# A change to a kernel

A Trainium2 kernel in Tile for eight cores. Each change is traced through the code before it is run; then its result is given, and at the end why.

## The inputs

From the reference program:

~~~python
kernel_name = 'mk_seq_postln_d1_jaxref_r8_c61703'
_drawn_inputs = setup_float32
def setup_float32(seed: int=0):
    np.random.seed(seed)
    _w = jnp.asarray
    def _L0_attn_setup():
        import jax, jax.numpy as jnp
        import numpy as np
        D_MODEL = 256
        N_HEADS = 16
        HEAD_DIM = D_MODEL // N_HEADS
        ROPE_THETA = 10000.0
        BATCH = 2
        SEQ_LEN = 256
        def _apply_rope(x):
            S = x.shape[2]
            inv_freq = 1.0 / ROPE_THETA ** (jnp.arange(0, HEAD_DIM, 2, dtype=jnp.float32) / HEAD_DIM)
            t = jnp.arange(S, dtype=jnp.float32)
            freqs = jnp.outer(t, inv_freq)
            cos = jnp.cos(freqs)
            sin = jnp.sin(freqs)
            x1 = x[..., 0::2]
            x2 = x[..., 1::2]
            rot = jnp.stack([x1 * cos - x2 * sin, x1 * sin + x2 * cos], axis=-1)
            return rot.reshape(x.shape)
        key = jax.random.key(0)
        ks = jax.random.split(key, 5)
        scale = 1.0 / np.sqrt(D_MODEL)
        x = jax.random.normal(ks[0], (BATCH, SEQ_LEN, D_MODEL), dtype=jnp.float32)
        Wq = jax.random.normal(ks[1], (D_MODEL, D_MODEL), dtype=jnp.float32) * scale
        Wk = jax.random.normal(ks[2], (D_MODEL, D_MODEL), dtype=jnp.float32) * scale
        Wv = jax.random.normal(ks[3], (D_MODEL, D_MODEL), dtype=jnp.float32) * scale
        Wo = jax.random.normal(ks[4], (D_MODEL, D_MODEL), dtype=jnp.float32) * scale
        return {'x': x, 'Wq': Wq, 'Wk': Wk, 'Wv': Wv, 'Wo': Wo}
    _L0_attn_in = _L0_attn_setup()
    def _L0_ffn_setup():
        import jax, jax.numpy as jnp
        import numpy as np
        def _sparsify_2to4(h):
            B, S, I = h.shape
            g = h.reshape(B, S, I // 4, 4)
            a = jnp.abs(g)
            _, idx = jax.lax.top_k(a, 2)
            pos = jnp.arange(4)
            mask = (pos == idx[..., 0:1]) | (pos == idx[..., 1:2])
            return (g * mask.astype(g.dtype)).reshape(B, S, I)
        key = jax.random.key(0)
        k1, k2, k3, k4 = jax.random.split(key, 4)
        B, S, H, I = (4, 256, 256, 1024)
        x = jax.random.normal(k1, (B, S, H), dtype=jnp.float32)
        w_gate = jax.random.normal(k2, (H, I), dtype=jnp.float32) / np.sqrt(H)
        w_up = jax.random.normal(k3, (H, I), dtype=jnp.float32) / np.sqrt(H)
        w_down = jax.random.normal(k4, (I, H), dtype=jnp.float32) / np.sqrt(I)
        return {'x': x, 'w_gate': w_gate, 'w_up': w_up, 'w_down': w_down}
    _L0_ffn_in = _L0_ffn_setup()
    _d = {'L0_attn_x': _L0_attn_in['x'], 'L0_attn_Wq': _L0_attn_in['Wq'], 'L0_attn_Wk': _L0_attn_in['Wk'], 'L0_attn_Wv': _L0_attn_in['Wv'], 'L0_attn_Wo': _L0_attn_in['Wo'], 'L0_ffn_w_gate': _L0_ffn_in['w_gate'], 'L0_ffn_w_up': _L0_ffn_in['w_up'], 'L0_ffn_w_down': _L0_ffn_in['w_down']}
    _x0 = _d['L0_attn_x']
    _d['L0_attn_x'] = jax.random.normal(jax.random.fold_in(jax.random.key(0), 1), (8, 512, 256), dtype=_x0.dtype)
    del _x0
    return _d
def setup_float32(seed=0):
    import zlib
    import numpy as np
    out = dict(_drawn_inputs(seed))
    spreads = {}
    factors = {}
    for name, (base, spread) in spreads.items():
        noise = np.random.default_rng([zlib.crc32(name.encode()), seed]).standard_normal(out[name].shape)
        drawn = base * np.exp(spread * noise) if base else spread * noise
        out[name] = jnp.asarray(drawn.astype(out[name].dtype))
    for name, factor in factors.items():
        out[name] = (out[name] * factor).astype(out[name].dtype)
    return out
def setup_inputs():
    return {k: jnp.asarray(v).astype(jnp.bfloat16) for k, v in setup_float32(0).items()}
~~~

## The kernel

This version passes the check below.

~~~python
import ml_dtypes
import numpy as np
import concourse.bass as bass
from concourse import mybir
from concourse.libnrt import CoreAddress, get_dma_mask_from_physical, logical_to_physical_core_id
BF = mybir.dt.bfloat16
F32 = mybir.dt.float32
ALU = mybir.AluOpType
ACT = mybir.ActivationFunctionType
S, D, NH, HD, I = 512, 256, 16, 16, 1024
NB = 4
def input_shard_spec():
    return {"L0_attn_x": (("core_a", "core_b", "hbm"), None, None)}
def _tables():
    inv = 1.0 / 10000.0 ** (np.arange(0, HD, 2, dtype=np.float64) / HD)
    ang = np.arange(S, dtype=np.float64)[None, :] * inv[:, None]
    cos = np.repeat(np.cos(ang), 2, axis=0)
    sin = np.repeat(np.sin(ang), 2, axis=0)
    rope = np.tile(np.concatenate([cos, sin], 0), (4, 1))
    d = np.zeros((32, 32))
    for j in range(8):
        e, o = 2 * j, 2 * j + 1
        ke = [(e, 1.0), (16 + o, -1.0)]
        ko = [(16 + e, 1.0), (o, 1.0)]
        for src, v in ke:
            d[src, e] += v
            d[src, 16 + o] -= v
        for src, v in ko:
            d[src, o] += v
            d[src, 16 + e] += v
    dd = np.zeros((128, 128))
    for h in range(4):
        dd[32 * h : 32 * h + 32, 32 * h : 32 * h + 32] = d
    return np.concatenate([np.eye(128), dd, rope], 1).astype(ml_dtypes.bfloat16)
def kernel(tc, ins, outs):
    nc = tc.nc
    x, out = ins["L0_attn_x"], outs[0]
    P = 128
    import contextlib
    with contextlib.ExitStack() as st:
        cst = st.enter_context(tc.sbuf_pool(name="cst", bufs=1))
        wk = st.enter_context(tc.sbuf_pool(name="wk", bufs=4))
        pp = st.enter_context(tc.sbuf_pool(name="pp", bufs=1))
        pS = st.enter_context(tc.psum_pool(name="pS", bufs=2))
        pG = st.enter_context(tc.psum_pool(name="pG", bufs=1))
        tab = nc.inline_tensor(_tables(), name="tabs")
        consts = cst.tile([P, 768], BF, name="consts")
        ident, dmat, rope = consts[:, 0:128], consts[:, 128:256], consts[:, 256:768]
        xs = cst.tile([P, NB, D], BF, name="xs")
        wq = cst.tile([P, 2, D], BF, name="wq")
        wkk = cst.tile([P, 2, D], BF, name="wkk")
        wv = cst.tile([P, 2, D], BF, name="wv")
        wo = cst.tile([P, 2, D], BF, name="wo")
        wg = cst.tile([P, 2, I], BF, name="wg")
        wu = cst.tile([P, 2, I], BF, name="wu")
        wd = cst.tile([P, 2, 4, D], BF, name="wd")
        def rows(nm):
            return ins["L0_" + nm][:, :].rearrange("(b p) d -> p b d", p=P)
        nc.sync.dma_start(consts[:, 0:256], tab[:, 0:256])
        nc.scalar.dma_start(xs[:], x[0].rearrange("(b p) d -> p b d", p=P))
        nc.sync.dma_start(wkk[:], rows("attn_Wk"))
        nc.scalar.dma_start(wq[:], rows("attn_Wq"))
        nc.sync.dma_start(consts[:, 256:768], tab[:, 256:768])
        nc.sync.dma_start(wv[:], rows("attn_Wv"))
        nc.sync.dma_start(wo[:], rows("attn_Wo"))
        nc.sync.dma_start(wg[:], rows("ffn_w_gate"))
        nc.sync.dma_start(wu[:], rows("ffn_w_up"))
        nc.sync.dma_start(wd[:], ins["L0_ffn_w_down"][:, :].rearrange("(a j r) h -> j a r h", j=P, r=4))
        vaug = cst.tile([P, NB, NH, HD + 1], BF, name="vaug")
        qm = cst.tile([P, 4, 4, S], BF, name="qm")
        U32 = mybir.dt.uint32
        nc.vector.memset(qm[:, :, :, 0:P].bitcast(U32), 0)
        nc.vector.memset(qm[:, :, :, P:S].bitcast(U32), 0)
        nc.gpsimd.memset(vaug[:, :, :, HD : HD + 1], 1.0)
        kd = cst.tile([P, 4, S], BF, name="kd")
        mhalf = cst.tile([P, 1], F32, name="mhalf")
        nc.gpsimd.memset(mhalf[:], -0.5)
        xT = cst.tile([P, 2, S], BF, name="xT")
        wqT = cst.tile([P, 2, 2 * D], BF, name="wqT")
        wkT = cst.tile([P, 2, 2 * D], BF, name="wkT")
        wvT = cst.tile([P, 2, D], BF, name="wvT")
        woT = cst.tile([P, 2, D], BF, name="woT")
        def copy(eng, o, i):
            if eng is nc.scalar:
                eng.copy(o, i)
            else:
                eng.tensor_copy(o, i)
        def transpose_w(dst, src, blks, eng):
            n = len(blks)
            ps = pS.tile([P, 2, n * P], BF, name="tps", tag="s")
            for k, b in enumerate(blks):
                for ib in range(2):
                    nc.tensor.transpose(ps[:, ib, k * P : (k + 1) * P], src[:, b, ib * P : (ib + 1) * P], ident)
            if dst.shape[2] == 2 * n * P:
                for ib in range(2):
                    o4 = dst[:, ib].rearrange("p (h t r) -> p h t r", t=2, r=HD)
                    i4 = ps[:, ib].rearrange("p (h r) -> p h r", r=HD).unsqueeze(2).to_broadcast([P, NH, 2, HD])
                    copy(nc.scalar if ib else nc.vector, o4, i4)
            else:
                copy(eng, dst, ps[:])
        transpose_w(xT[:, :, 0:P], xs, [0], nc.vector)
        transpose_w(wkT, wkk, [0, 1], None)
        transpose_w(wqT, wq, [0, 1], None)
        ropeb = rope.rearrange("p (b q) -> p b q", b=NB)
        def proj0():
            sl = slice(0, P)
            rp = ropeb[:, 0:1, :].to_broadcast([P, 4, P])
            kps = pS.tile([P, 4, P], F32, name="kps", tag="s")
            for g in range(4):
                for ib in range(2):
                    nc.tensor.matmul(kps[:, g, :], wkT[:, ib, g * P : (g + 1) * P], xT[:, ib, sl], start=ib == 0, stop=ib == 1)
            kx = wk.tile([P, 4, P], BF, name="kx")
            nc.vector.tensor_mul(kx[:], kps[:], rp)
            qps = pS.tile([P, 4, P], F32, name="qps", tag="s")
            for g in range(4):
                for ib in range(2):
                    nc.tensor.matmul(qps[:, g, :], wqT[:, ib, g * P : (g + 1) * P], xT[:, ib, sl], start=ib == 0, stop=ib == 1)
            kps2 = pS.tile([P, 4, P], F32, name="kps2", tag="s")
            nc.tensor.matmul(kps2[:], dmat, kx[:], start=True, stop=True)
            nc.scalar.copy(kd[:, :, sl], kps2[:])
            qx = wk.tile([P, 4, P], BF, name="qx")
            nc.vector.tensor_mul(qx[:], qps[:], rp)
            for hl in range(4):
                r = slice(32 * hl, 32 * hl + 32)
                nc.vector.tensor_copy(qm[r, :, hl, sl], qx[r, :, :])
        R = S - P
        qxr = cst.tile([P, 4, R], BF, name="qxr")
        def proj_rest(gp):
            gs = slice(2 * gp, 2 * gp + 2)
            rp = rope[:, P:S].unsqueeze(1).to_broadcast([P, 2, R])
            kps = pS.tile([P, 2, S], F32, name="kps", tag="s")
            for t in range(2):
                g = 2 * gp + t
                for ib in range(2):
                    nc.tensor.matmul(kps[:, t, 0:R], wkT[:, ib, g * P : (g + 1) * P], xT[:, ib, P:S], start=ib == 0, stop=ib == 1)
            kx = wk.tile([P, 2, R], BF, name="kxr")
            nc.vector.tensor_mul(kx[:], kps[:, :, 0:R], rp)
            qps = pS.tile([P, 2, S], F32, name="qps", tag="s")
            for t in range(2):
                g = 2 * gp + t
                for ib in range(2):
                    nc.tensor.matmul(qps[:, t, 0:R], wqT[:, ib, g * P : (g + 1) * P], xT[:, ib, P:S], start=ib == 0, stop=ib == 1)
            kps2 = pS.tile([P, 2, S], F32, name="kps2", tag="s")
            for t in range(2):
                nc.tensor.matmul(kps2[:, t, 0:R], dmat, kx[:, t], start=True, stop=True)
            nc.scalar.copy(kd[:, gs, P:S], kps2[:, :, 0:R])
            nc.vector.tensor_mul(qxr[:, gs], qps[:, :, 0:R], rp)
            for hl in range(4):
                r = slice(32 * hl, 32 * hl + 32)
                nc.sync.dma_start(qm[r, gs, hl, P:S], qxr[r, gs, :])
        def vproj(blk):
            sl = slice(blk * P, (blk + 1) * P)
            vps = pS.tile([P, D], F32, name="vps", tag="s")
            for ib in range(2):
                nc.tensor.matmul(vps[:], xT[:, ib, sl], wvT[:, ib, :], start=ib == 0, stop=ib == 1)
            nc.scalar.copy(vaug[:, blk, :, 0:HD], vps[:].rearrange("p (h r) -> p h r", h=NH))
        own = pp.tile([P, NB, D], BF, name="own")
        gat = pp.tile([P, NB, 8, D], BF, name="gat")
        def layernorm(ps, dst, tg):
            zb = wk.tile([P, D], BF, name="zb" + tg)
            stt = wk.tile([P, 6], F32, name="stt" + tg)
            mv = wk.tile([P, 2], F32, name="mv" + tg)
            rs = wk.tile([P, 1], F32, name="rs" + tg)
            ve = wk.tile([P, 1], F32, name="ve" + tg)
            nc.scalar.copy(zb[:], ps)
            nc.vector.bn_stats(stt[:], zb[:])
            nc.vector.bn_aggr(mv[:], stt[:])
            nc.vector.tensor_scalar_add(ve[:], mv[:, 1:2], 1e-5)
            nc.gpsimd.tensor_tensor(rs[:], ve[:], mhalf[:], ALU.pow)
            nc.vector.tensor_scalar(dst, zb[:], mv[:, 0:1], rs[:], ALU.subtract, ALU.mult)
        x1s, mids = {}, {}
        def attention(i):
            o = pG.tile([P, NH, HD + 1], F32, name="o", tag="o")
            sl = slice(i * P, (i + 1) * P)
            pairs = [(g, kb) for g in range(4) for kb in range(i + 1)]
            pts = {}
            for n in range(0, len(pairs), 2):
                two = pairs[n : n + 2]
                sp = pS.tile([P, 2, 4, P], F32, name="sp", tag="s")
                for t, (g, kb) in enumerate(two):
                    nc.tensor.matmul(sp[:, t], kd[:, g, kb * P : (kb + 1) * P], qm[:, g, :, sl], start=True, stop=True)
                pt = wk.tile([P, 2, 4, P], BF, name="pt", bufs=12)
                nc.scalar.activation(pt[:], sp[:], ACT.Exp, scale=0.25)
                for t, (g, kb) in enumerate(two):
                    if kb == i:
                        nc.gpsimd.affine_select(
                            out=pt[:, t], in_=pt[:, t], pattern=[[0, 4], [1, P]], compare_op=ALU.is_ge,
                            fill=0.0, base=0, channel_multiplier=-1,
                        )
                    pts[g, kb] = pt[:, t]
                for g, kb in two:
                    if kb == i:
                        for hl in range(4):
                            h = 4 * g + hl
                            for k2 in range(i + 1):
                                nc.tensor.matmul(o[:, h], pts[g, k2][:, hl], vaug[:, k2, h], start=k2 == 0, stop=k2 == i)
                yield
            rec = wk.tile([P, NH, 1], F32, name="rec")
            nc.vector.reciprocal(rec[:], o[:, :, HD : HD + 1])
            at = wk.tile([P, D], BF, name="at")
            nc.vector.tensor_mul(at[:].rearrange("p (h r) -> p h r", h=NH), o[:, :, 0:HD], rec[:].to_broadcast([P, NH, HD]))
            tp = pG.tile([P, 2, P], BF, name="tp", tag="o")
            for b in range(2):
                nc.tensor.transpose(tp[:, b], at[:, b * P : (b + 1) * P], ident)
            aT = wk.tile([P, 2, P], BF, name="aT")
            nc.vector.tensor_copy(aT[:], tp[:])
            z = pG.tile([P, D], F32, name="z", tag="o")
            for b in range(2):
                nc.tensor.matmul(z[:], aT[:, b], woT[:, b], start=b == 0, stop=False)
            for b in range(2):
                nc.tensor.matmul(z[:, b * P : (b + 1) * P], xT[:, b, sl], ident, start=False, stop=b == 1)
            x1 = wk.tile([P, D], BF, name="x1")
            layernorm(z[:], x1[:], "a")
            x1s[i] = x1
            yield
        def ffn(i):
            x1 = x1s[i]
            tp = pG.tile([P, 2, P], BF, name="tp2", tag="o")
            for b in range(2):
                nc.tensor.transpose(tp[:, b], x1[:, b * P : (b + 1) * P], ident)
            x1T = wk.tile([P, 2, P], BF, name="x1T")
            nc.vector.tensor_copy(x1T[:], tp[:])
            yield
            h = wk.tile([P, 2, 4, P], BF, name="h")
            for jb in range(2):
                gps = pG.tile([P, 4, P], F32, name="gps", tag="g")
                ups = pG.tile([P, 4, P], F32, name="ups", tag="u")
                for ps, w in ((gps, wg), (ups, wu)):
                    for r in range(4):
                        for b in range(2):
                            lhs = w[:, b, jb * 512 + r : (jb + 1) * 512 : 4]
                            nc.tensor.matmul(ps[:, r], lhs, x1T[:, b], start=b == 0, stop=b == 1)
                th = wk.tile([P, 4, P], BF, name="th")
                nc.scalar.activation(th[:], gps[:], ACT.Tanh, scale=0.5)
                t1 = wk.tile([P, 4, P], BF, name="t1")
                nc.vector.scalar_tensor_tensor(t1[:], th[:], 1.0, gps[:], ALU.add, ALU.mult)
                nc.vector.scalar_tensor_tensor(h[:, jb], t1[:], 0.5, ups[:], ALU.mult, ALU.mult)
                yield
            a = wk.tile([P, 2, 4, P], BF, name="a")
            c = wk.tile([P, 2, 2, P], BF, name="c")
            mm = wk.tile([P, 2, 4, P], BF, name="mm")
            wl = wk.tile([P, 2, 4, P], BF, name="wl")
            dd = wk.tile([P, 2, 1, P], BF, name="dd")
            e = wk.tile([P, 2, 2, P], BF, name="e")
            kp = wk.tile([P, 2, 4, P], BF, name="kp")
            hk = wk.tile([P, 2, 4, P], BF, name="hk")
            U16 = mybir.dt.uint16
            V = nc.vector
            V.tensor_single_scalar(a[:].bitcast(U16), h[:].bitcast(U16), 0x7FFF, ALU.bitwise_and)
            ev, od = a[:, :, 0::2], a[:, :, 1::2]
            V.tensor_tensor(mm[:, :, 0::3], ev, od, ALU.max)
            V.tensor_tensor(mm[:, :, 1:3], ev, od, ALU.min)
            V.tensor_tensor(c[:], ev, od, ALU.is_ge)
            V.tensor_tensor(wl[:, :, 0:2], mm[:, :, 0:2], mm[:, :, 2:4], ALU.is_ge)
            V.tensor_scalar(wl[:, :, 2:4], wl[:, :, 0:2], -1.0, 1.0, ALU.mult, ALU.add)
            V.tensor_sub(dd[:], wl[:, :, 0:1], wl[:, :, 1:2])
            V.tensor_mul(e[:], c[:], dd[:].to_broadcast([P, 2, 2, P]))
            V.tensor_add(kp[:, :, 0::2], wl[:, :, 1:3], e[:])
            V.tensor_sub(kp[:, :, 1::2], wl[:, :, 0::3], e[:])
            for jb in range(2):
                V.tensor_mul(hk[:, jb], kp[:, jb], h[:, jb])
            mids[i] = x1T, hk
            yield
        def down(i):
            x1T, hk = mids[i]
            z = pG.tile([P, D], F32, name="z2", tag="t")
            for jb in range(2):
                for r in range(4):
                    nc.tensor.matmul(z[:], hk[:, jb, r], wd[:, jb, r], start=jb + r == 0, stop=False)
            for b in range(2):
                nc.tensor.matmul(z[:, b * P : (b + 1) * P], x1T[:, b], ident, start=False, stop=b == 1)
            layernorm(z[:], own[:, i], "f")
        def ship(n, blks):
            lo, hi = blks[0], blks[-1] + 1
            nc.sync.dma_start(out[0, lo * P : hi * P, :].rearrange("(b p) d -> p b d", p=P), own[:, lo:hi])
            recv = cc.sems[n]
            for arm in tc.SwitchCoreId([mybir.EngineType.Pool, mybir.EngineType.SP], n=128):
                rank = arm.logical % 8
                base = arm.logical - rank
                if rank:
                    peer = logical_to_physical_core_id(base, arm.node_id_4)
                    ca = CoreAddress.from_physical(peer)
                    mask = get_dma_mask_from_physical(arm.pa.phys, peer)
                    for b in blks:
                        cc.remote_dma(gat[:, b, rank], own[:, b], remote_sem=recv, pid=ca.pnc, routing_id=ca.rid, dma_engine_mask=mask)
                else:
                    if n == 0:
                        cc.wait_entry_barrier(synchronizes=[gat[:]])
                    inc = 0
                    for r in range(1, 8):
                        m = get_dma_mask_from_physical(logical_to_physical_core_id(base + r, arm.node_id_4), arm.pa.phys)
                        inc += bin(m).count("1") * len(blks)
                    cc.wait_inc(recv, inc, acquire=[gat[:, lo:hi]])
                    for b in blks:
                        nc.sync.dma_start(out[1:8, b * P : (b + 1) * P, :].rearrange("r p d -> p r d"), gat[:, b, 1:8])
        proj0()
        transpose_w(wvT[:], wv, [0, 1], nc.scalar)
        vproj(0)
        transpose_w(xT[:, :, P:S], xs, [1, 2, 3], nc.vector)
        with tc.collective(replica_groups=[list(range(8))], shared_outs=[gat[:]], sems=2) as cc:
            transpose_w(woT[:], wo, [0, 1], nc.vector)
            def go(gen, n=1):
                for _ in range(n):
                    next(gen, None)
            A = [attention(i) for i in range(NB)]
            F = [ffn(i) for i in range(NB)]
            go(A[0], 2)
            proj_rest(0)
            go(A[0], 9)
            proj_rest(1)
            for b in range(1, NB):
                vproj(b)
            for i in range(1, NB):
                n = 2 * (i + 1)
                go(F[i - 1], 1)
                go(A[i], 2)
                go(F[i - 1], 1)
                go(A[i], 1)
                go(F[i - 1], 1)
                go(A[i], 1)
                go(F[i - 1], 1)
                go(A[i], (n - 4) // 2)
                down(i - 1)
                go(A[i], 20)
            go(F[NB - 1], 9)
            ship(0, [0, 1, 2])
            down(NB - 1)
            ship(1, [3])
~~~

## The check

Each version is built for the chip and then run in the instruction-level simulator with its race detector on. The run must end, and the outputs must be finite and agree with the reference within bounds. A version can fail by a data race, a semaphore race, a deadlock, NaN or inf, wrong values, a read of memory that it has not written, or a refusal by the build. The simulator fills memory that was never written with NaN and refuses most reads of bytes that still belong to an earlier tile. Tile gives a tile its slot at its first write; tiles of one tag take their slots in the order in which the code first writes them, while other ready work may be reordered; a deadlock over slots is found when the kernel is built.

## Change 1, to the kernel above

~~~diff
--- before.py
+++ after.py
@@ -56,12 +56,18 @@
         wd = cst.tile([P, 2, 4, D], BF, name="wd")
         def rows(nm):
             return ins["L0_" + nm][:, :].rearrange("(b p) d -> p b d", p=P)
-        nc.sync.dma_start(consts[:, 0:256], tab[:, 0:256])
-        nc.scalar.dma_start(xs[:], x[0].rearrange("(b p) d -> p b d", p=P))
+        warm = cst.tile([P, S], BF, name="warm")
+        nc.vector.memset(warm[:].bitcast(mybir.dt.uint32), 0)
+        wps = pG.tile([P, S], F32, name="wps", tag="t")
+        for k in range(9):
+            nc.tensor.matmul(wps[:], warm[:, 0:P], warm[:], start=True, stop=True)
+        nc.sync.dma_start(xs[:, 0], x[0, 0:P, :])
+        nc.scalar.dma_start(consts[:, 0:256], tab[:, 0:256])
         nc.sync.dma_start(wkk[:], rows("attn_Wk"))
         nc.scalar.dma_start(wq[:], rows("attn_Wq"))
         nc.sync.dma_start(consts[:, 256:768], tab[:, 256:768])
         nc.sync.dma_start(wv[:], rows("attn_Wv"))
+        nc.sync.dma_start(xs[:, 1:4], x[0, P:S, :].rearrange("(b p) d -> p b d", p=P))
         nc.sync.dma_start(wo[:], rows("attn_Wo"))
         nc.sync.dma_start(wg[:], rows("ffn_w_gate"))
         nc.sync.dma_start(wu[:], rows("ffn_w_up"))
@@ -70,7 +76,7 @@
         qm = cst.tile([P, 4, 4, S], BF, name="qm")
         U32 = mybir.dt.uint32
         nc.vector.memset(qm[:, :, :, 0:P].bitcast(U32), 0)
-        nc.vector.memset(qm[:, :, :, P:S].bitcast(U32), 0)
+        nc.gpsimd.memset(qm[:, :, :, P:S].bitcast(U32), 0)
         nc.gpsimd.memset(vaug[:, :, :, HD : HD + 1], 1.0)
         kd = cst.tile([P, 4, S], BF, name="kd")
         mhalf = cst.tile([P, 1], F32, name="mhalf")
@@ -87,7 +93,7 @@
                 eng.tensor_copy(o, i)
         def transpose_w(dst, src, blks, eng):
             n = len(blks)
-            ps = pS.tile([P, 2, n * P], BF, name="tps", tag="s")
+            ps = pS.tile([P, 2, 1024], BF, name="tps", tag="s")[:, :, 0 : n * P]
             for k, b in enumerate(blks):
                 for ib in range(2):
                     nc.tensor.transpose(ps[:, ib, k * P : (k + 1) * P], src[:, b, ib * P : (ib + 1) * P], ident)
@@ -97,7 +103,7 @@
                     i4 = ps[:, ib].rearrange("p (h r) -> p h r", r=HD).unsqueeze(2).to_broadcast([P, NH, 2, HD])
                     copy(nc.scalar if ib else nc.vector, o4, i4)
             else:
-                copy(eng, dst, ps[:])
+                copy(eng, dst, ps)
         transpose_w(xT[:, :, 0:P], xs, [0], nc.vector)
         transpose_w(wkT, wkk, [0, 1], None)
         transpose_w(wqT, wq, [0, 1], None)
@@ -181,6 +187,7 @@
                     nc.tensor.matmul(sp[:, t], kd[:, g, kb * P : (kb + 1) * P], qm[:, g, :, sl], start=True, stop=True)
                 pt = wk.tile([P, 2, 4, P], BF, name="pt", bufs=12)
                 nc.scalar.activation(pt[:], sp[:], ACT.Exp, scale=0.25)
+                yield
                 for t, (g, kb) in enumerate(two):
                     if kb == i:
                         nc.gpsimd.affine_select(
@@ -188,6 +195,7 @@
                             fill=0.0, base=0, channel_multiplier=-1,
                         )
                     pts[g, kb] = pt[:, t]
+                yield
                 for g, kb in two:
                     if kb == i:
                         for hl in range(4):
@@ -293,35 +301,36 @@
                     cc.wait_inc(recv, inc, acquire=[gat[:, lo:hi]])
                     for b in blks:
                         nc.sync.dma_start(out[1:8, b * P : (b + 1) * P, :].rearrange("r p d -> p r d"), gat[:, b, 1:8])
+        def go(gen, n=1):
+            for _ in range(n):
+                next(gen, None)
+        A = [attention(i) for i in range(NB)]
+        F = [ffn(i) for i in range(NB)]
         proj0()
+        go(A[0], 5)
         transpose_w(wvT[:], wv, [0, 1], nc.scalar)
         vproj(0)
-        transpose_w(xT[:, :, P:S], xs, [1, 2, 3], nc.vector)
+        go(A[0], 2)
+        transpose_w(woT[:], wo, [0, 1], nc.vector)
+        go(A[0], 9)
+        transpose_w(xT[:, :, P:S], xs, [1, 2, 3], nc.scalar)
         with tc.collective(replica_groups=[list(range(8))], shared_outs=[gat[:]], sems=2) as cc:
-            transpose_w(woT[:], wo, [0, 1], nc.vector)
-            def go(gen, n=1):
-                for _ in range(n):
-                    next(gen, None)
-            A = [attention(i) for i in range(NB)]
-            F = [ffn(i) for i in range(NB)]
-            go(A[0], 2)
             proj_rest(0)
-            go(A[0], 9)
             proj_rest(1)
             for b in range(1, NB):
                 vproj(b)
             for i in range(1, NB):
                 n = 2 * (i + 1)
                 go(F[i - 1], 1)
-                go(A[i], 2)
+                go(A[i], 4)
                 go(F[i - 1], 1)
-                go(A[i], 1)
+                go(A[i], 3)
                 go(F[i - 1], 1)
-                go(A[i], 1)
+                go(A[i], 3)
                 go(F[i - 1], 1)
-                go(A[i], (n - 4) // 2)
+                go(A[i], 3 * (n - 4) // 2)
                 down(i - 1)
-                go(A[i], 20)
+                go(A[i], 40)
             go(F[NB - 1], 9)
             ship(0, [0, 1, 2])
             down(NB - 1)
~~~

### Trace

1. Hunks in order.
   - Loads: new tile `warm` (SBUF, 1 KiB per partition) and `wps` (pool `pG`, tag "t"), nine matmuls, `xs` load split in two, first `consts` load moved to the scalar queue.
   - The `qm[:, :, :, P:S]` memset moves from Vector to GpSimd.
   - `transpose_w`: `ps` becomes `[P, 2, 1024]` BF sliced to `n * P`, tag "s"; `copy(eng, dst, ps)`.
   - `attention`: two more `yield` lines per chunk.
   - Tail: `go`, `A`, `F` move up; `A[0]` is stepped between the transposes; the step counts of `A[i]` change.

2. Warm-up operands. `warm[:].bitcast(uint32)` is 256 words, all written by `nc.vector.memset` before the matmuls read it. `lhsT` is `warm[:, 0:P]`, 128 by 128, and the moving side is 512 wide, so the fp32 output is 2 KiB, one bank. The Trainium skill's PSUM page limits one matmul output to one bank, and 512 fp32 fits exactly. Each matmul has `start=True`, and all run on the TensorE queue.

3. Does `wps` block tag "t"? That tag has one slot; its later users are the `z2` tiles in `down`. `wps` is first written before any `z2` and its last accessor is the ninth matmul, so it can be released. Nobody reads it. The bank count: tag "s" holds 2 slots of 4 KiB (`sp` is 2*4*128*4 = 4096 B), 4 banks; tags "o", "g", "u", "t" take one bank each. That gives 8 of 8, with `wps` at the full 2 KiB of its bank.

4. Loads. `xs[:, 0]` takes `x[0, 0:P, :]`, shape [128, 256]; `xs[:, 1:4]` takes rows 128 to 511 as [128, 3, 256]. Together they cover all four blocks. The first transpose reads block 0 only, and `[1, 2, 3]` are read after the second load in program order. `consts[:, 0:256]` holds `ident` and `dmat`, written on the scalar queue before use in code order.

5. GpSimd memset of `qm`. It touches SBUF only, 384 BF columns as 192 words. The later `nc.sync.dma_start(qm[r, gs, hl, P:S], ...)` is a write after it in the same tile, which is tracked. The read for block 0, `qm[:, g, :, 0:P]`, is outside those columns.

6. `transpose_w`. The tile is 2*1024*2 = 4096 B, so `ib` 0 and `ib` 1 each start a bank. For n = 3 the used run is 768 B, for n = 2 it is 512 B, for n = 1 it is 256 B. `ps[:, ib].rearrange("p (h r) -> ...")` sees 256 columns for n = 2, which gives h = 16. The copies read only `0 : n * P`, all of which the transposes wrote. Shapes agree with `dst`.

7. Steps of `A[0]`. With i = 0, `pairs` is (0,0), (1,0), (2,0), (3,0), so two chunks. In each chunk the pauses fall:
   - after `nc.scalar.activation(pt[:], sp[:], ...)`;
   - after the loop with `affine_select` and `pts[g, kb] = pt[:, t]`;
   - after the loop that issues `nc.tensor.matmul(o[:, h], pts[g, k2][:, hl], vaug[:, k2, h], ...)`, the old `yield`.

   Chunk 0 gives yields 1, 2, 3; chunk 1 gives 4, 5, 6; the layernorm tail gives 7.

8. Which part runs in `go(A[0], 5)`? It is called straight after `proj0()`. Call 1 issues the scores and exp of g = 0, 1. Call 2 masks them. Call 3 issues the `o` matmuls for h = 0 to 7 with `vaug[:, 0, h]`. Calls 4 and 5 do scores, exp and mask of g = 2, 3. Is `vaug[:, 0, :, 0:HD]` written by call 3?

9. Writers of `vaug`: `nc.gpsimd.memset(vaug[:, :, :, HD : HD + 1], 1.0)`, which is column 16 only, and `nc.scalar.copy(vaug[:, blk, :, 0:HD], ...)` in `vproj`. `vproj(0)` stands after `go(A[0], 5)`, after the `wvT` transposes. The moving operand `vaug[:, 0, h]` is 17 wide, so columns 0 to 15 have no writer before those reads. Tile derives dependencies from the order of the code: the later copy becomes a write after the read and must wait for it. No reordering can put the copy first. The matmuls of heads 0 to 7 therefore read never-written SBUF, NaN in the simulator. `cst` has one slot per name, so no earlier data lies there.

10. The next call, `go(A[0], 2)`. Call 6 issues the `o` matmuls for h = 8 to 15, now after `vproj(0)`, so those are sound. Call 7 runs the tail: `rec`, `at`, `tp`, `aT`, then `nc.tensor.matmul(z[:], aT[:, b], woT[:, b], ...)`. Is `woT` written? Its only writer is `transpose_w(woT[:], wo, [0, 1], nc.vector)`, which is the line after `go(A[0], 2)`. So the whole `woT` tile is read before its first write, and it has no slot yet, since a slot comes at the first write. This is a second fault of the same kind. How the builder treats a read of a tile without a slot is not printed.

11. Did the earlier code order these? There `go(A[0], 2)` came after `vproj(0)` and `woT`, with all of them traced first. The new order with three yields per chunk moves both reads ahead of their writers.

12. Remaining steps for i = 1: `n` = 4, eight pairs, 4 chunks, 12 yields plus one. The counts 4, 3, 3, 0, then 40 finish it. For i = 3, `n` = 8, 3*4//2 = 6, sum 16 of 24 chunk steps, then 40. `F[i - 1]` reads `x1s[i - 1]` at its first step, set by a finished `A[i - 1]`. Twelve `pt` slots against 8 chunks for i = 3 raise no slot cycle: a chunk's tiles are read within the chunks of that group, and the order stays monotone.

13. Weighing. Two reads precede every write of their bytes: `vaug[:, 0, 0..7, 0:16]` at call 3 and `woT` at call 7, certain on every schedule. The first shows either when the build handles `woT` or when the PE reads `vaug`; both are reads of memory that was never written. NaN in `o`, then `at` and `z`, is the consequence that could be reported instead, and a refusal by the build over the slotless `woT` is the other possibility. The forecast is a failure by an unwritten read.

Verdict before the run: it reads memory that it has not written, or goes out of bounds (chance of passing: 3 in 100).

### Result

The version read memory that it had not written, or went out of bounds.

~~~text
concourse.bass_interp.WorkerFailure: Worker process crashed during simulation: 1 (exit code 1), 2 (exit code 1), 3 (exit code 1), 4 (exit code 1), 5 (exit code 1), 6 (exit code 1), 7 (exit code 1), 8 (exit code 1)
Worker 1 raised RuntimeError: Attempt to read data for sbuf tensor vaug_141 (id: 16) accessed memory that's partially uninitialized
(The other workers' errors are in this exception's `raised`, and on stderr.)
~~~

## Trying a fix

Step 9 found this fault: `vaug_141` in Worker 1's message is `vaug`, partially uninitialized because only column 16 was written. The first group must stop after two steps, before its `o` matmuls. That also moves call 7 behind the `woT` transposes, closing step 10's fault.

~~~diff
--- before.py
+++ after.py
@@ -308,5 +308,5 @@
         F = [ffn(i) for i in range(NB)]
         proj0()
-        go(A[0], 5)
+        go(A[0], 2)
         transpose_w(wvT[:], wv, [0, 1], nc.scalar)
         vproj(0)
~~~

Calls 1 and 2 need only `kd` and `qm`. Calls 3 and 4 follow `vproj(0)`, and calls 5 to 7 follow the `woT` transposes, so both unwritten reads close. The later group of nine still exhausts `A[0]` before `F[0]`. PSUM stays at 8 banks, and each `sp` is consumed by its exp before the pause. The remaining risk is another fault in the moved loads or the warm-up that the first one hid; it looks small. Chance of passing: 91 in 100.

The patched version passed the check.

The run confirms that the patched order satisfies the check; the patched version was not run on a chip. The patch cures the order of `vaug` and `woT`. It gives up issuing chunk 1's scores and exp before the `wvT` transposes.

## Why change 1 failed

Tile takes dependencies from the order of the code: a read traced before its writer turns the later write into a write after that read, so no schedule can supply the value. Before the change, `vproj(0)` and the `woT` transposes both stood ahead of the first step of `A[0]`, so every read in the generator had its writers behind it.

A chip would be harmed too: the matmuls would take whatever lies in those SBUF bytes, since the value copy comes after them (not run).

The trace in hindsight. Steps 7 to 9 hold and decided it. Step 10 rightly found a second read before its writer. In the patched version four calls stand before the `woT` transposes, and the tail, call 7, comes after them, inside `go(A[0], 9)`. Step 10 left open how the builder treats a tile without a slot: the message comes from simulation, so the build did not refuse, but it does not show what was done about `woT`.

To carry over. When the steps of a generator are moved ahead of other code, count which `yield` each `go` reaches and check that every tile read by then, column by column, has its writer earlier in the code.
